# A change to a kernel

A Trainium2 kernel in raw Bass. Each change is traced through the code before it is run; then its result is given, and at the end why.

## The inputs

The reference program's inputs, by name, type and shape:

~~~text
x: float32 [8, 512, 512]
ctx_1024: float32 [8, 120, 512]
L0_xattn_Wk: float32 [512, 512]
L0_xattn_Wv: float32 [512, 512]
L0_xattn_bv: float32 [512]
L0_xattn_Wq: float32 [512, 512]
L0_xattn_bq: float32 [512]
L0_xattn_Wo: float32 [512, 512]
L0_xattn_bo: float32 [512]
L0_ffn_Wg: float32 [512, 8]
L0_ffn_bg: float32 [8]
L0_ffn_W1: float32 [8, 512, 512]
L0_ffn_b1: float32 [8, 512]
L0_ffn_W2: float32 [8, 512, 512]
L0_ffn_b2: float32 [8, 512]
~~~

## The kernel

This version passes the check below. Parts that the changes do not touch are left out, as marked.

~~~python
import concourse.bass as bass
from concourse import mybir
from contextlib import ExitStack
F32 = mybir.dt.float32
BF16 = mybir.dt.bfloat16
I32 = mybir.dt.int32
ALU = mybir.AluOpType
ACT = mybir.ActivationFunctionType
AX = mybir.AxisListType
P = 128
D = 512
C = D // P
B = 8
S = 512
K = 120
E = 8
T = B * S
EPS = 1e-5
SCALE = float(D) ** -0.5
NT = T // P
U = 8
G = 4
NTURN = NT // U
ROW = D + 4
SPAN = P + T
DUMMY = E * SPAN
NJ = (T + E * (P - 1)) // P
R = 3
NJTURN = NJ // R
OOB = T + 1
def need(eng, sem, value):
    if not (isinstance(value, int) and value <= 0):
        eng.wait_ge(sem, value)
def wait_apart(eng, sem, value, waits):
    if isinstance(value, int):
        return need(eng, sem, value)
    eng.wait_ge(sem, value)
    eng.sem_inc(waits, 1)
class Count:
    def __init__(self, sem, base=0):
        self.sem, self.base, self.n = sem, base, 0
    def inc(self, ins):
        self.n += 1
        return ins.then_inc(self.sem, 1)
    @property
    def value(self):
        return self.base + self.n
def is_tile(t):
    return not isinstance(t, int) or 0 <= t < NT
def build(nc, x, ctx_in, Wk, Wv, bv, Wq, bq, Wo, bo, Wg, bg, W1, b1, W2, b2, out):
    x_rows = x.rearrange("b s d -> (b s) d")
    out_rows = out.rearrange("b s d -> (b s) d")
    routed = nc.dram_tensor("routed_rows", (E * SPAN + P, ROW), F32, kind="Internal").ap()
    ctx = ExitStack()
    with ctx:
        def sb(name, shape, dt=F32):
            return ctx.enter_context(nc.sbuf_tensor(name, shape, dt))
        def sem(name):
            return ctx.enter_context(nc.semaphore(name))
# ... lines 60 to 63 left out
        work = sb("work", [P, U * ROW + 4 * D])
        key_bias = sb("key_bias", [1, B * P])
        val_gate = sb("value_gate_columns", [K, B * E])
        ident = sb("identity", [P, P])
        ones_f = sb("ones_f32", [P, P])
        ones_h = sb("ones_bf16", [P, P], BF16)
        before = sb("strictly_before", [P, P], BF16)
        wg_sb = sb("gate_weights", [P, C, E])
        bg_bc = sb("gate_bias", [P, E])
        gate_sum = sb("gate_weight_sums", [P, E])
        vg_bias = sb("value_gate_bias", [P, E])
        slot_base = sb("slot_base", [P, E])
        first_pick = sb("first_pick_rank", [P, E])
        half = sb("minus_half", [P, NT])
        brow12 = sb("bias_rows", [3 * C, P])
# ... lines 79 to 86 left out
        ve2 = sb("var_eps_x1", [P, U])
        rstd1 = sb("rstd_x", [P, NT])
        std1 = sb("std_x", [P, NT])
        negm1 = sb("neg_mean_x", [P, NT])
# ... lines 91 to 93 left out
        rinv = sb("row_sum_inverses", [P, U])
        za = sb("gate_from_x", [P, U, E])
        z = sb("gate_logits", [P, U, E])
        dm = sb("mean_difference", [P, G])
        zt = sb("gate_scratch", [P, G, E])
        zm = sb("gate_max", [P, G])
        pick = sb("expert_one_hot", [P, G, E], BF16)
        seen = sb("picks_seen", [P, G + 1, E], BF16)
        slot_f = sb("slot_float", [P, G])
        slot_i = sb("slot_index", [P, U], I32)
        cnt = sb("expert_counts", [P, E])
        ti = sb("tiles_int", [P, E], I32)
# ... lines 106 to 112 left out
        rows = work[:, 0:U * ROW].rearrange("p (u r) -> p u r", u=U)
# ... lines 114 to 122 left out
        wv_sb, wo_sb = (w_of[:, 6, m, :].rearrange("p (c n) -> p c n", c=C) for m in range(2))
# ... lines 124 to 126 left out
        bo_cb = w_of[:, 3, 0, D:2 * D].rearrange("p (c t) -> p c t", c=C)
# ... lines 128 to 131 left out
        def carve(n):
            at[0] += n
            return work[:, at[0] - n:at[0]]
# ... lines 135 to 141 left out
        bank = [ctx.enter_context(nc.psum_tensor(f"bank{n}", [P, D], F32)) for n in range(8)]
        ld = {n: sem(f"loaded_{n}") for n in ("wk", "wq", "ctx", "wv", "wo", "wg", "bias", "bo", "bg")}
# ... lines 144 to 146 left out
        consts = sem("constants_ready")
        pool_seq = sem("pool_sequence")
        dve_seq = sem("vector_sequence")
        pool_waits = sem("pool_waits_passed")
        dve_waits = sem("vector_waits_passed")
        pre_mm = sem("preparation_products")
        pre_act = sem("preparation_copies_act")
        pre_dve = sem("preparation_copies_dve")
# ... lines 155 to 166 left out
        pv_done = sem("values_mixed")
        x1_done = sem("x1_done")
        stats2 = sem("stats_of_x1")
        scal2 = sem("scales_of_x1")
        picked = sem("experts_picked")
        ranked = sem("ranks_done")
        slotted = sem("slots_ready")
        sent = [sem(f"rows_routed_{g}") for g in range(2)]
        counted = sem("experts_counted")
        tabled = sem("tile_table_ready")
        row_in = [sem(f"row_tile_loaded_{r}") for r in range(R)]
        xn2_ready = sem("xn2_ready")
# ... lines 179 to 187 left out
        out_done = sem("output_tile_ready")
        out_sent = [sem(f"output_sent_{r}") for r in range(R)]
        NCONST = 11
        jobs = (["dve"] + ["act"] * (C + 1 + B + C + C + 2 + 2 * C + 2) + ["dve"] * (3 + 2 * B))
        J_BIAS = 0
        J_KQ = 1
        J_U = J_KQ + C
        J_CTX = J_U + 1
        J_WOT = J_CTX + B
        J_OV = J_WOT + C
        J_WOG = J_OV + C
        J_WVG = J_WOG + 1
        J_KEYS = J_WVG + 1
        J_KB = J_KEYS + 2 * C
        J_VB = J_KB + 2
        J_VGB = J_VB + 1
        J_GSUM = J_VGB + 1
        J_VAL = J_GSUM + 1
        NJOBS = J_VAL + 2 * B
        assert NJOBS == len(jobs)
        def copied(eng, n):
            same = sum(1 for who in jobs[:n + 1] if who == jobs[n])
            eng.wait_ge(pre_act if jobs[n] == "act" else pre_dve, same)
        block = ctx.enter_context(nc.Block())
        @block.sync
        def _(sp):
            def chunked(w):
                return w.rearrange("(c p) n -> p c n", p=P)
            def load_expert(e):
                sp.dma_start(w_of[:, e, 0, :].rearrange("p (c n) -> p c n", c=C), chunked(W1[e])).then_inc(w_in, 16)
                sp.dma_start(w_of[:, e, 1, :].rearrange("p (c n) -> p c n", c=C), chunked(W2[e])).then_inc(w_in, 16)
# ... lines 219 to 232 left out
            def load_x(t, u):
                need(sp, x1_done, 2 * t - 2 * U + 2)
                sp.dma_start(xs[:, u, :], x_rows[bass.ds(t * P, P), :]).then_inc(x_in[u], 16)
# ... lines 236 to 263 left out
        def _(pool):
            seq = Count(pool_seq)
            def link(ins):
                seq.inc(ins)
                pool.wait_ge(pool_seq, seq.value)
            pool.sem_inc(res_ready, R)
            nc.gpsimd.memset(ones_f[:, :], 1.0).then_inc(consts, 1)
            nc.gpsimd.memset(ones_h[:, :], 1.0).then_inc(consts, 1)
            nc.gpsimd.memset(half[:, :], -0.5).then_inc(consts, 1)
            nc.gpsimd.memset(key_bias[:, :], 0.0).then_inc(consts, 1)
            nc.gpsimd.memset(seen[:, 0, :], 0.0).then_inc(consts, 1)
            link(nc.gpsimd.memset(ident[:, :], 0.0))
            nc.gpsimd.affine_select(out=ident[:, :], in_=ident[:, :], compare_op=ALU.not_equal, fill=1.0, base=0,
                                    pattern=[[-1, P]], channel_multiplier=1).then_inc(consts, 1)
            link(nc.gpsimd.memset(before[:, :], 1.0))
            nc.gpsimd.affine_select(out=before[:, :], in_=before[:, :], compare_op=ALU.is_gt, fill=0.0, base=0,
                                    pattern=[[1, P]], channel_multiplier=-1).then_inc(consts, 1)
            nc.gpsimd.iota(slot_base[:, :], pattern=[[SPAN, E]], base=P, channel_multiplier=0,
                           allow_small_or_imprecise_dtypes=True).then_inc(consts, 1)
            nc.gpsimd.iota(first_pick[:, :], pattern=[[-1, E]], base=E, channel_multiplier=0,
                           allow_small_or_imprecise_dtypes=True).then_inc(consts, 1)
            nc.gpsimd.iota(jota[:, :], pattern=[[1, NJ]], base=0, channel_multiplier=0,
                           allow_small_or_imprecise_dtypes=True).then_inc(consts, 1)
            nc.gpsimd.iota(eota[:, :], pattern=[[1, E]], base=0, channel_multiplier=0,
                           allow_small_or_imprecise_dtypes=True).then_inc(consts, 1)
# ... lines 289 to 300 left out
            nc.gpsimd.tensor_tensor(nmr1[:, :], negm1[:, :], rstd1[:, :], ALU.mult).then_inc(scal1, 1)
            nc.gpsimd.tensor_tensor(std1[:, :], ve1[:, :], rstd1[:, :], ALU.mult).then_inc(scal1, 1)
            def scale(c, n, g):
                gs = slice(G * g, G * (g + 1))
                wait_apart(pool, stats2, n + 1, pool_waits)
                c.inc(nc.gpsimd.tensor_scalar(ve2[:, gs], mv2[:, gs, 1], EPS, 1.0, ALU.add, ALU.mult))
                c.inc(nc.gpsimd.tensor_scalar(rows[:, gs, D], mv2[:, gs, 0], -1.0, 0.0, ALU.mult, ALU.add))
                wait_apart(pool, pool_seq, c.value, pool_waits)
                nc.gpsimd.tensor_tensor(rows[:, gs, D + 1], ve2[:, gs], half[:, 0:G], ALU.pow).then_inc(scal2, 1)
            def route(n, g):
                wait_apart(pool, slotted, n + 1, pool_waits)
                for j in range(G * g, G * (g + 1)):
                    pool.indirect_dma_start(routed, bass.IndirectOffsetOnAxis(ap=slot_i[:, j:j + 1], axis=0),
                                            rows[:, j, :], None).then_inc(sent[g], 16)
            def renumber(c, i, g):
                gs = slice(G * g, G * (g + 1))
                wait_apart(pool, sent[g], i * 16 * G + 16 * G, pool_waits)
                c.inc(nc.gpsimd.tensor_scalar(ids[:, gs], ids[:, gs], float(P * U), 1.0, ALU.add, ALU.mult))
                wait_apart(pool, pool_seq, c.value, pool_waits)
            per_turn = 2 * 3
            start = seq.value
            with pool.Fori(0, NTURN) as i:
                c = Count(pool_seq, start + i * per_turn)
# ... lines 324 to 329 left out
            def normalise(j, r, turn):
                wait_apart(pool, row_in[r], 16 * turn + 16, pool_waits)
                wait_apart(pool, tx2_done, j, pool_waits)
                nc.gpsimd.tensor_scalar(xn2, rrow[r][:, 0:D], rrow[r][:, D:D + 1], rrow[r][:, D + 1:D + 2],
                                        ALU.add, ALU.mult).then_inc(xn2_ready, 1)
                wait_apart(pool, out_sent[r], 16 * turn, pool_waits)
                ex = pool.value_load(table[0:1, 2, bass.ds(j, 1)], min_val=0, max_val=(E - 1) * D)
                nc.gpsimd.tensor_copy(out_id[:, r:r + 1], rrow[r][:, D + 2:D + 3].bitcast(I32))
                nc.gpsimd.tensor_tensor(res[r], rrow[r][:, 0:D], vals[:, bass.ds(ex, D)],
                                        ALU.add).then_inc(res_ready, 1)
            def send(j, r):
                wait_apart(pool, out_done, j + 1, pool_waits)
                pool.indirect_dma_start(out_rows, bass.IndirectOffsetOnAxis(ap=out_id[:, r:r + 1], axis=0),
                                        res[r], None, bounds_check=T - 1, oob_is_err=False).then_inc(out_sent[r], 16)
# ... lines 344 to 357 left out
        def _(act):
# ... lines 359 to 365 left out
            def copy(n, dst, src, scale=1.0):
                assert jobs[n] == "act"
                act.wait_ge(pre_mm, n + 1)
                nc.scalar.activation(dst, src, ACT.Copy, scale=scale).then_inc(pre_act, 1)
# ... lines 370 to 395 left out
            def normalise(t, j, turn):
                act.wait_ge(x_in[j], turn * 16 + 16)
                need(act, tx_done, t - 1)
                nc.scalar.activation(xn[j % 2], xs[:, j, :], ACT.Identity, bias=nmr1[:, bass.ds(t, 1)],
                                     scale=rstd1[:, bass.ds(t, 1)]).then_inc(xn_ready, 1)
            def xT(t, j):
                act.wait_ge(tx_done, t + 1)
                need(act, s_done, t)
                nc.scalar.activation(xnT, bank[0][:, :].rearrange("p (c t) -> p c t", c=C),
                                     ACT.Copy).then_inc(xT_done, 1)
            def exp(t, j):
                act.wait_ge(s_read, 2 * t + 2)
                need(act, pt_done, t - 1)
                nc.scalar.activation(prob[j % 2], bank[2 + j % 2][:, 0:K], ACT.Exp, bias=negmax[:, j:j + 1],
                                     accum_out=rowsum[:, j:j + 1]).then_inc(exp_done, 1)
            def pT(t, j):
                act.wait_ge(pt_done, t + 1)
                need(act, pv_done, t - 1)
                nc.scalar.activation(probT[j % 2], bank[4 + j % 2][0:K, 0:P], ACT.Copy).then_inc(pT_done, 1)
            def step(k, j, turn):
                if is_tile(k):
                    normalise(k, j, turn)
                    xT(k, j)
                if is_tile(k - 1):
                    exp(k - 1, (j - 1) % U)
                if is_tile(k - 2):
                    pT(k - 2, (j - 2) % U)
            act.wait_ge(scal1, 2)
            act.wait_ge(pre_mm, NJOBS)
            for k in range(U):
                step(k, k, 0)
            with act.Fori(1, NTURN) as i:
                for j in range(U):
                    step(i * U + j, j, i)
            for k in range(NT, NT + 3):
                step(k, k % U, NTURN)
            act.wait_ge(tabled, 1)
            act.wait_ge(sent[1], 16 * G * NTURN)
            def x2T_copy(j):
                act.wait_ge(tx2_done, j + 1)
                act.wait_ge(h_done, j)
                nc.scalar.activation(x2T, bank[0][:, :].rearrange("p (c t) -> p c t", c=C),
                                     ACT.Copy).then_inc(x2T_done, 1)
            def gelu(j):
                act.wait_ge(hb_done, j + 1)
                act.wait_ge(tg_done, j)
                nc.scalar.activation(gel, hid, ACT.Gelu).then_inc(g_done, 1)
            def gT_copy(j):
                act.wait_ge(tg_done, j + 1)
                act.wait_ge(y_done, j)
                nc.scalar.activation(gelT, bank[2][:, :].rearrange("p (c t) -> p c t", c=C),
                                     ACT.Copy).then_inc(gT_done, 1)
# ... lines 448 to 458 left out
        def _(dve):
            seq = Count(dve_seq)
            def link(ins):
                seq.inc(ins)
                dve.wait_ge(dve_seq, seq.value)
            def ready(n):
                assert jobs[n] == "dve"
                dve.wait_ge(pre_mm, n + 1)
            n = J_BIAS
            ready(n)
            nc.vector.tensor_copy(bcol[:, :], bank[n % 8][:, 0:3 * C]).then_inc(pre_dve, 1)
            dve.wait_ge(pre_dve, 1)
            link(nc.vector.tensor_copy(bv_bc, bcol[:, C:2 * C].unsqueeze(2).to_broadcast([P, C, P])))
            link(nc.vector.tensor_copy(bo_cb, bcol[:, 2 * C:3 * C].unsqueeze(2).to_broadcast([P, C, P])))
            for n in range(NT // G):
                dve.wait_ge(xg_in[n % 2], 16 * (n // 2 + 1))
                for u in range(G):
                    seq.inc(nc.vector.bn_stats(stats[:, u, :], xs[:, G * (n % 2) + u, :]))
                dve.wait_ge(dve_seq, seq.value)
                for u in range(G):
                    nc.vector.bn_aggr(mv1[:, G * n + u, :], stats[:, u, :]).then_inc(stats1, 1)
                dve.wait_ge(stats1, G * (n + 1))
            dve.wait_ge(ld["wg"], 16)
            keys4 = keys[:, :].rearrange("p (b c k) -> p b c k", b=B, c=C)
            for c in range(C):
                link(nc.vector.tensor_copy(keys4[:, :, c, K:P], wg_sb[:, c:c + 1, :].to_broadcast([P, B, E])))
            n = J_VB
            ready(n)
            dve.wait_ge(ld["bo"], 16)
            nc.vector.tensor_tensor(val_bias, bank[n % 8][:, :], bo_bc, ALU.add).then_inc(pre_dve, 1)
            for n, dst in ((J_VGB, vg_bias), (J_GSUM, gate_sum)):
                ready(n)
                nc.vector.tensor_copy(dst[:, :], bank[n % 8][:, 0:E]).then_inc(pre_dve, 1)
            dve.wait_ge(pre_dve, 4)
            for b in range(B):
                n = J_VAL + 2 * b
# ... lines 495 to 499 left out
                nc.vector.tensor_tensor(val_gate[:, E * b:E * (b + 1)], bank[n % 8][0:K, 0:E], vg_bias[0:K, :],
                                        ALU.add).then_inc(pre_dve, 1)
            dve.wait_ge(ld["bg"], 16)
            dve.wait_ge(scal1, 2)
            def done(c):
                wait_apart(dve, dve_seq, c.value, dve_waits)
            def pick_experts(c, n, g):
                gs = slice(G * g, G * (g + 1))
                def link(ins):
                    c.inc(ins)
                    dve.wait_ge(dve_seq, c.value)
                def over_e(a):
                    return a.unsqueeze(2).to_broadcast([P, G, E])
                def over_t(a):
                    return a.unsqueeze(1).to_broadcast([P, G, E])
                dve.wait_ge(scal2, n + 1)
                link(nc.vector.tensor_tensor(dm[:, :], rows[:, gs, D], negm1[:, bass.ds(n * G, G)], ALU.subtract))
                link(nc.vector.tensor_tensor(zt[:, :, :], over_t(gate_sum[:, :]), over_e(dm[:, :]), ALU.mult))
                link(nc.vector.tensor_tensor(zt[:, :, :], zt[:, :, :], z[:, gs, :], ALU.add))
                link(nc.vector.tensor_tensor(zt[:, :, :], zt[:, :, :], over_e(rows[:, gs, D + 1]), ALU.mult))
                link(nc.vector.tensor_tensor(zt[:, :, :], zt[:, :, :], over_t(bg_bc[:, :]), ALU.add))
                link(nc.vector.tensor_reduce(zm[:, :], zt[:, :, :], AX.X, ALU.max))
                link(nc.vector.tensor_tensor(zt[:, :, :], zt[:, :, :], over_e(zm[:, :]), ALU.is_equal))
                link(nc.vector.tensor_tensor(zt[:, :, :], zt[:, :, :], over_t(first_pick[:, :]), ALU.mult))
                link(nc.vector.tensor_reduce(zm[:, :], zt[:, :, :], AX.X, ALU.max))
                link(nc.vector.tensor_tensor(pick[:, :, :], over_t(first_pick[:, :]), over_e(zm[:, :]), ALU.is_equal))
                for q in range(G):
                    ins = nc.vector.tensor_tensor(seen[:, q + 1, :], seen[:, q, :], pick[:, q, :], ALU.add)
                    if q < G - 1:
                        link(ins)
                    else:
                        ins.then_inc(picked, 1)
            def place(c, n, g):
                gs = slice(G * g, G * (g + 1))
                def link(ins):
                    c.inc(ins)
                    dve.wait_ge(dve_seq, c.value)
                dve.wait_ge(ranked, n + 1)
                link(nc.vector.tensor_tensor(zt[:, :, :], bank[1][:, 0:G * E].rearrange("p (t e) -> p t e", t=G),
                                             slot_base[:, :].unsqueeze(1).to_broadcast([P, G, E]), ALU.add))
                link(nc.vector.tensor_tensor(zt[:, :, :], zt[:, :, :], pick[:, :, :], ALU.mult))
                link(nc.vector.tensor_reduce(slot_f[:, :], zt[:, :, :], AX.X, ALU.add))
                link(nc.vector.tensor_copy(seen[:, 0, :], seen[:, G, :]))
                nc.vector.tensor_copy(slot_i[:, gs], slot_f[:, :]).then_inc(slotted, 1)
            def read_scores(t, j):
                dve.wait_ge(s_done, t + 1)
                nc.vector.tensor_scalar(za[:, j, :], bank[2 + j % 2][:, K:P], std1[:, bass.ds(t, 1)], None,
                                        ALU.mult).then_inc(s_read, 1)
                nc.vector.tensor_reduce(negmax[:, j:j + 1], bank[2 + j % 2][:, 0:K], AX.X, ALU.max,
                                        negate=True).then_inc(s_read, 1)
            def mixed(c, t, j, turn):
                dve.wait_ge(exp_done, t + 1)
                c.inc(nc.vector.reciprocal(rinv[:, j:j + 1], rowsum[:, j:j + 1]))
                dve.wait_ge(dve_seq, c.value)
                dve.wait_ge(pv_done, t + 1)
                nc.vector.scalar_tensor_tensor(z[:, j, :], bank[4 + j % 2][:, P:P + E], rinv[:, j:j + 1],
                                               za[:, j, :], ALU.mult, ALU.add).then_inc(x1_done, 1)
                need(dve, sent[j // G], 16 * G * turn)
                nc.vector.scalar_tensor_tensor(rows[:, j, 0:D], bank[6 + j % 2][:, :], rinv[:, j:j + 1],
                                               xs[:, j, :], ALU.mult, ALU.add).then_inc(x1_done, 1)
                dve.wait_ge(x1_done, 2 * t + 2)
                c.inc(nc.vector.bn_stats(stats[:, j, :], rows[:, j, 0:D]))
                done(c)
                ins = nc.vector.bn_aggr(mv2[:, j, :], stats[:, j, :])
                if j % G == G - 1:
                    ins.then_inc(stats2, 1)
                else:
                    c.inc(ins)
            def step(c, k, j, turn):
                if is_tile(k - 1):
                    read_scores(k - 1, (j - 1) % U)
                if is_tile(k - 3):
                    mixed(c, k - 3, (j - 3) % U, turn if j >= 3 else turn - 1)
                if j % G == G - 1 and is_tile(k - 7):
                    pick_experts(c, 2 * turn + (j - 7) // G, (j - 7) // G % 2)
                if j % G == 0 and is_tile(k - 8):
                    place(c, 2 * turn + (j - 8) // G, (j - 8) // G % 2)
            for k in range(U):
                step(seq, k, k, 0)
            per_turn = U + 2 * U - 2 + 2 * (10 + G - 1 + 4)
            start = seq.value
            with dve.Fori(1, NTURN) as i:
                c = Count(dve_seq, start + i * per_turn - per_turn)
                for j in range(U):
                    step(c, i * U + j, j, i)
                assert c.n == per_turn, c.n
            c = Count(dve_seq, start + (NTURN - 1) * per_turn)
            for k in range(NT, NT + U + 1):
                step(c, k, k % U, k // U)
            def link(ins):
                c.inc(ins)
                dve.wait_ge(dve_seq, c.value)
            dve.wait_ge(counted, 1)
            link(nc.vector.tensor_copy(cnt[:, :], bank[0][:, 0:E]))
            link(nc.vector.tensor_scalar(ti[:, :], cnt[:, :], float(P - 1), None, ALU.add))
            link(nc.vector.tensor_single_scalar(ti[:, :], ti[:, :], P.bit_length() - 1, ALU.arith_shift_right))
            link(nc.vector.tensor_copy(cum[:, 0, :], ti[:, :]))
# ... lines 597 to 621 left out
            def bias(j):
                ex = dve.value_load(table[0:1, 2, bass.ds(j, 1)], min_val=0, max_val=(E - 1) * D)
                dve.wait_ge(h_done, j + 1)
                dve.wait_ge(g_done, j)
                nc.vector.tensor_tensor(hid, bank[1][:, :], keys[:, bass.ds(ex, D)], ALU.add).then_inc(hb_done, 1)
            def finish(j, r):
                dve.wait_ge(y_done, j + 1)
                dve.wait_ge(res_ready, j + 1 + R)
                nc.vector.tensor_tensor(res[r], bank[3][:, :], res[r], ALU.add).then_inc(out_done, 1)
# ... lines 631 to 641 left out
        def _(pe):
            mm = nc.tensor.matmul
            pe.wait_ge(consts, NCONST)
            def free(n):
                if n >= 8:
                    copied(pe, n - 8)
            pe.wait_ge(ld["bias"], 48)
            n = J_BIAS
            nc.tensor.transpose(bank[n % 8][:, 0:3 * C], brow12[:, :], ident[0:3 * C, 0:3 * C]).then_inc(pre_mm, 1)
            pe.wait_ge(ld["wk"], 16)
            pe.wait_ge(ld["wq"], 16)
            for k in range(C):
                n = J_KQ + k
# ... lines 655 to 685 left out
            for k in range(C):
                n = J_OV + k
                free(n)
                for e in range(C):
                    last = mm(bank[n % 8][:, :], wv_sb[:, e, P * k:P * (k + 1)], woT[:, e, :],
                              start=(e == 0), stop=(e == C - 1))
                last.then_inc(pre_mm, 1)
            pe.wait_ge(ld["wg"], 16)
            n = J_WOG
            free(n)
            for c in range(C):
                for e in range(C):
                    last = mm(bank[n % 8][:, E * c:E * (c + 1)], wo_sb[:, e, P * c:P * (c + 1)], wg_sb[:, e, :],
                              start=(e == 0), stop=(e == C - 1))
            last.then_inc(pre_mm, 1)
            n = J_WVG
            free(n)
# ... lines 703 to 736 left out
            for e in range(C):
                mm(bank[n % 8][:, 0:E], bv_bc[:, e, :], wo_gate[:, e, :], start=(e == 0), stop=False)
            for e in range(C):
                last = mm(bank[n % 8][:, 0:E], bo_cb[:, e, :], wg_sb[:, e, :], start=False, stop=(e == C - 1))
            last.then_inc(pre_mm, 1)
            n = J_GSUM
            free(n)
            for e in range(C):
                last = mm(bank[n % 8][:, 0:E], ones_f[:, :], wg_sb[:, e, :], start=(e == 0), stop=(e == C - 1))
            last.then_inc(pre_mm, 1)
            for k in range(C):
                copied(pe, J_OV + k)
# ... lines 749 to 759 left out
            def transpose_x(t, j):
                pe.wait_ge(xn_ready, t + 1)
                need(pe, xT_done, t)
                for c in range(C):
                    last = nc.tensor.transpose(bank[0][:, P * c:P * (c + 1)], xn[j % 2][:, P * c:P * (c + 1)],
                                               ident[:, :])
                last.then_inc(tx_done, 1)
            def scores(t, j, b):
                pe.wait_ge(xT_done, t + 1)
                for c in range(C):
                    mm(bank[2 + j % 2][:, 0:P], xnT[:, c, :], keys[:, bass.ds((b * C + c) * P, P)],
                       start=(c == 0), stop=False)
                mm(bank[2 + j % 2][:, 0:P], ones_f[0:1, :], key_bias[:, bass.ds(b * P, P)],
                   start=False, stop=True).then_inc(s_done, 1)
            def transpose_p(t, j):
                pe.wait_ge(exp_done, t + 1)
                need(pe, x1_done, 2 * t - 3)
                nc.tensor.transpose(bank[4 + j % 2][0:K, 0:P], prob[j % 2], ident[:, :]).then_inc(pt_done, 1)
            def mix(t, j, b):
                pe.wait_ge(pT_done, t + 1)
                need(pe, x1_done, 2 * t - 2)
                mm(bank[4 + j % 2][:, P:P + E], probT[j % 2], val_gate[:, bass.ds(b * E, E)], start=True, stop=True)
                mm(bank[6 + j % 2][:, :], probT[j % 2], vals[0:K, bass.ds(b * D, D)], start=True, stop=True)\
                    .then_inc(pv_done, 1)
            def rank(n):
                pe.wait_ge(picked, n + 1)
                o = bank[1][:, 0:G * E]
                mm(o, before[:, :], pick[:, :, :].rearrange("p t e -> p (t e)"), start=True, stop=False)
                mm(o, ones_h[:, :], seen[:, 0:G, :].rearrange("p t e -> p (t e)"), start=False, stop=True)\
                    .then_inc(ranked, 1)
            def step(k, j, turn):
                if is_tile(k):
                    transpose_x(k, j)
                if is_tile(k - 1):
                    scores(k - 1, (j - 1) % U, 2 * turn + (j - 1) // G)
                if is_tile(k - 2):
                    transpose_p(k - 2, (j - 2) % U)
                if is_tile(k - 3):
                    mix(k - 3, (j - 3) % U, 2 * turn + (j - 3) // G)
                if j % G == G - 1 and is_tile(k - 7):
                    rank(2 * turn + (j - 7) // G)
            for k in range(U):
                step(k, k, 0)
            with pe.Fori(1, NTURN) as i:
                for j in range(U):
                    step(i * U + j, j, i)
            for k in range(NT, NT + U):
                step(k, k % U, k // U)
            pe.wait_ge(slotted, 2 * NTURN)
            mm(bank[0][:, 0:E], ones_h[:, :], seen[:, 0, :], start=True, stop=True).then_inc(counted, 1)
            pe.wait_ge(tabled, 1)
            pe.wait_ge(w_in, 16 * 2 * E)
            def transpose_x2(j):
                pe.wait_ge(xn2_ready, j + 1)
                pe.wait_ge(x2T_done, j)
                for c in range(C):
                    last = nc.tensor.transpose(bank[0][:, P * c:P * (c + 1)], xn2[:, P * c:P * (c + 1)], ident[:, :])
                last.then_inc(tx2_done, 1)
            def up(j, ex):
                pe.wait_ge(x2T_done, j + 1)
                pe.wait_ge(hb_done, j)
                for c in range(C):
                    last = mm(bank[1][:, :], x2T[:, c, :], wall[:, bass.ds(ex + c * D, D)],
                              start=(c == 0), stop=(c == C - 1))
                last.then_inc(h_done, 1)
            def transpose_g(j):
                pe.wait_ge(g_done, j + 1)
                pe.wait_ge(gT_done, j)
                for c in range(C):
                    last = nc.tensor.transpose(bank[2][:, P * c:P * (c + 1)], gel[:, P * c:P * (c + 1)], ident[:, :])
                last.then_inc(tg_done, 1)
            def down(j, ex):
                pe.wait_ge(gT_done, j + 1)
                pe.wait_ge(out_done, j)
                for c in range(C):
                    last = mm(bank[3][:, :], gelT[:, c, :], wall[:, bass.ds(ex + (C + c) * D, D)],
                              start=(c == 0), stop=(c == C - 1))
                last.then_inc(y_done, 1)
            def expert(j):
                return pe.value_load(table[0:1, 1, bass.ds(j, 1)], min_val=0, max_val=(E - 1) * 2 * C * D)
# ... lines 840 to 852 left out
_INS = ["x", "ctx_1024", "L0_xattn_Wk", "L0_xattn_Wv", "L0_xattn_bv", "L0_xattn_Wq", "L0_xattn_bq", "L0_xattn_Wo",
        "L0_xattn_bo", "L0_ffn_Wg", "L0_ffn_bg", "L0_ffn_W1", "L0_ffn_b1", "L0_ffn_W2", "L0_ffn_b2"]
def kernel(**inputs):
# ... lines 856 to 860 left out
    for name in _INS:
        a = np.ascontiguousarray(inputs[name])
        arrays[f"in_{name}"] = a
        args.append(nc.dram_tensor(f"in_{name}", a.shape, mybir.dt.from_np(a.dtype), kind="ExternalInput").ap())
    args.append(nc.dram_tensor("out_x", (B, S, D), F32, kind="ExternalOutput").ap())
# ... lines 866 to 869 left out
~~~

## The check

Each version is built for the chip and then run in the instruction-level simulator with its race detector on. The run must end, and the outputs must be finite and agree with the reference within bounds. A version can fail by a data race, a semaphore race, a deadlock, NaN or inf, wrong values, a read of memory that it has not written, or a refusal by the build. The simulator fills memory that was never written with NaN and refuses most reads of bytes that still belong to an earlier tile.

## Change 1, to the kernel above

~~~diff
--- before.py
+++ after.py
@@ -2,7 +2,7 @@
 from concourse import mybir
 from contextlib import ExitStack
 F32 = mybir.dt.float32
-BF16 = mybir.dt.bfloat16
+F16 = mybir.dt.float16
 I32 = mybir.dt.int32
 ALU = mybir.AluOpType
 ACT = mybir.ActivationFunctionType
@@ -66,13 +66,13 @@
         val_gate = sb("value_gate_columns", [K, B * E])
         ident = sb("identity", [P, P])
         ones_f = sb("ones_f32", [P, P])
-        ones_h = sb("ones_bf16", [P, P], BF16)
-        before = sb("strictly_before", [P, P], BF16)
+        ones_h = sb("ones_f16", [P, P], F16)
+        before = sb("strictly_before", [P, P], F16)
         wg_sb = sb("gate_weights", [P, C, E])
         bg_bc = sb("gate_bias", [P, E])
-        gate_sum = sb("gate_weight_sums", [P, E])
+        wg_mid = sb("gate_weights_centred", [P, C, E])
         vg_bias = sb("value_gate_bias", [P, E])
-        slot_base = sb("slot_base", [P, E])
+        base_row = sb("expert_base_rows", [P, E])
         first_pick = sb("first_pick_rank", [P, E])
         half = sb("minus_half", [P, NT])
         brow12 = sb("bias_rows", [3 * C, P])
@@ -94,12 +94,13 @@
         rinv = sb("row_sum_inverses", [P, U])
         za = sb("gate_from_x", [P, U, E])
         z = sb("gate_logits", [P, U, E])
-        dm = sb("mean_difference", [P, G])
+        zs = sb("gate_logits_scaled", [P, G, E])
+        zl = sb("gate_logits_biased", [P, G, E])
         zt = sb("gate_scratch", [P, G, E])
         zm = sb("gate_max", [P, G])
-        pick = sb("expert_one_hot", [P, G, E], BF16)
-        seen = sb("picks_seen", [P, G + 1, E], BF16)
-        slot_f = sb("slot_float", [P, G])
+        pick = sb("expert_one_hot", [P, G, E], F16)
+        picks = sb("group_picks", [P, E], F16)
+        seen = sb("picks_seen", [P, 2, E], F16)
         slot_i = sb("slot_index", [P, U], I32)
         cnt = sb("expert_counts", [P, E])
         ti = sb("tiles_int", [P, E], I32)
@@ -167,11 +168,12 @@
         pv_done = sem("values_mixed")
         x1_done = sem("x1_done")
         stats2 = sem("stats_of_x1")
-        scal2 = sem("scales_of_x1")
+        scal2 = sem("logits_ready")
         picked = sem("experts_picked")
         ranked = sem("ranks_done")
         slotted = sem("slots_ready")
         sent = [sem(f"rows_routed_{g}") for g in range(2)]
+        pairs_counted = sem("picks_all_seen")
         counted = sem("experts_counted")
         tabled = sem("tile_table_ready")
         row_in = [sem(f"row_tile_loaded_{r}") for r in range(R)]
@@ -188,9 +190,10 @@
         out_done = sem("output_tile_ready")
         out_sent = [sem(f"output_sent_{r}") for r in range(R)]
         NCONST = 11
-        jobs = (["dve"] + ["act"] * (C + 1 + B + C + C + 2 + 2 * C + 2) + ["dve"] * (3 + 2 * B))
+        jobs = (["dve"] + ["dve"] + ["act"] * (C + 1 + B + C + C + 2 + 2 * C + 2) + ["dve"] * (2 + 2 * B))
         J_BIAS = 0
-        J_KQ = 1
+        J_GSUM = 1
+        J_KQ = 2
         J_U = J_KQ + C
         J_CTX = J_U + 1
         J_WOT = J_CTX + B
@@ -201,8 +204,7 @@
         J_KB = J_KEYS + 2 * C
         J_VB = J_KB + 2
         J_VGB = J_VB + 1
-        J_GSUM = J_VGB + 1
-        J_VAL = J_GSUM + 1
+        J_VAL = J_VGB + 1
         NJOBS = J_VAL + 2 * B
         assert NJOBS == len(jobs)
         def copied(eng, n):
@@ -271,14 +273,15 @@
             nc.gpsimd.memset(ones_h[:, :], 1.0).then_inc(consts, 1)
             nc.gpsimd.memset(half[:, :], -0.5).then_inc(consts, 1)
             nc.gpsimd.memset(key_bias[:, :], 0.0).then_inc(consts, 1)
-            nc.gpsimd.memset(seen[:, 0, :], 0.0).then_inc(consts, 1)
+            nc.gpsimd.iota(seen[:, 0, :], pattern=[[SPAN // P, E]], base=1, channel_multiplier=0,
+                           allow_small_or_imprecise_dtypes=True).then_inc(consts, 1)
             link(nc.gpsimd.memset(ident[:, :], 0.0))
             nc.gpsimd.affine_select(out=ident[:, :], in_=ident[:, :], compare_op=ALU.not_equal, fill=1.0, base=0,
                                     pattern=[[-1, P]], channel_multiplier=1).then_inc(consts, 1)
             link(nc.gpsimd.memset(before[:, :], 1.0))
             nc.gpsimd.affine_select(out=before[:, :], in_=before[:, :], compare_op=ALU.is_gt, fill=0.0, base=0,
                                     pattern=[[1, P]], channel_multiplier=-1).then_inc(consts, 1)
-            nc.gpsimd.iota(slot_base[:, :], pattern=[[SPAN, E]], base=P, channel_multiplier=0,
+            nc.gpsimd.iota(base_row[:, :], pattern=[[SPAN, E]], base=P, channel_multiplier=0,
                            allow_small_or_imprecise_dtypes=True).then_inc(consts, 1)
             nc.gpsimd.iota(first_pick[:, :], pattern=[[-1, E]], base=E, channel_multiplier=0,
                            allow_small_or_imprecise_dtypes=True).then_inc(consts, 1)
@@ -304,9 +307,16 @@
                 gs = slice(G * g, G * (g + 1))
                 wait_apart(pool, stats2, n + 1, pool_waits)
                 c.inc(nc.gpsimd.tensor_scalar(ve2[:, gs], mv2[:, gs, 1], EPS, 1.0, ALU.add, ALU.mult))
+                wait_apart(pool, pool_seq, c.value, pool_waits)
+                c.inc(nc.gpsimd.tensor_tensor(rows[:, gs, D + 1], ve2[:, gs], half[:, 0:G], ALU.pow))
+                wait_apart(pool, pool_seq, c.value, pool_waits)
+                c.inc(nc.gpsimd.tensor_tensor(zs[:, :, :], z[:, gs, :],
+                                              rows[:, gs, D + 1].unsqueeze(2).to_broadcast([P, G, E]), ALU.mult))
+                wait_apart(pool, pool_seq, c.value, pool_waits)
+                nc.gpsimd.tensor_tensor(zl[:, :, :], zs[:, :, :], bg_bc[:, :].unsqueeze(1).to_broadcast([P, G, E]),
+                                        ALU.add).then_inc(scal2, 1)
                 c.inc(nc.gpsimd.tensor_scalar(rows[:, gs, D], mv2[:, gs, 0], -1.0, 0.0, ALU.mult, ALU.add))
                 wait_apart(pool, pool_seq, c.value, pool_waits)
-                nc.gpsimd.tensor_tensor(rows[:, gs, D + 1], ve2[:, gs], half[:, 0:G], ALU.pow).then_inc(scal2, 1)
             def route(n, g):
                 wait_apart(pool, slotted, n + 1, pool_waits)
                 for j in range(G * g, G * (g + 1)):
@@ -317,7 +327,8 @@
                 wait_apart(pool, sent[g], i * 16 * G + 16 * G, pool_waits)
                 c.inc(nc.gpsimd.tensor_scalar(ids[:, gs], ids[:, gs], float(P * U), 1.0, ALU.add, ALU.mult))
                 wait_apart(pool, pool_seq, c.value, pool_waits)
-            per_turn = 2 * 3
+            pool.wait_ge(ld["bg"], 16)
+            per_turn = 2 * 5
             start = seq.value
             with pool.Fori(0, NTURN) as i:
                 c = Count(pool_seq, start + i * per_turn)
@@ -413,8 +424,9 @@
                 need(act, pv_done, t - 1)
                 nc.scalar.activation(probT[j % 2], bank[4 + j % 2][0:K, 0:P], ACT.Copy).then_inc(pT_done, 1)
             def step(k, j, turn):
+                if is_tile(k + 1):
+                    normalise(k + 1, (j + 1) % U, turn + (j + 1) // U)
                 if is_tile(k):
-                    normalise(k, j, turn)
                     xT(k, j)
                 if is_tile(k - 1):
                     exp(k - 1, (j - 1) % U)
@@ -422,13 +434,13 @@
                     pT(k - 2, (j - 2) % U)
             act.wait_ge(scal1, 2)
             act.wait_ge(pre_mm, NJOBS)
-            for k in range(U):
-                step(k, k, 0)
+            for k in range(-1, U - 1):
+                step(k, k % U, k // U)
             with act.Fori(1, NTURN) as i:
                 for j in range(U):
-                    step(i * U + j, j, i)
-            for k in range(NT, NT + 3):
-                step(k, k % U, NTURN)
+                    step(i * U + j - 1, (j - 1) % U, i + (j - 1) // U)
+            for k in range(NT - 1, NT + 3):
+                step(k, k % U, k // U)
             act.wait_ge(tabled, 1)
             act.wait_ge(sent[1], 16 * G * NTURN)
             def x2T_copy(j):
@@ -470,6 +482,11 @@
             dve.wait_ge(pre_dve, 1)
             link(nc.vector.tensor_copy(bv_bc, bcol[:, C:2 * C].unsqueeze(2).to_broadcast([P, C, P])))
             link(nc.vector.tensor_copy(bo_cb, bcol[:, 2 * C:3 * C].unsqueeze(2).to_broadcast([P, C, P])))
+            n = J_GSUM
+            ready(n)
+            dve.wait_ge(ld["wg"], 16)
+            nc.vector.scalar_tensor_tensor(wg_mid[:, :, :], bank[n % 8][:, 0:C * E].rearrange("p (c e) -> p c e", c=C),
+                                           -1.0 / D, wg_sb[:, :, :], ALU.mult, ALU.add).then_inc(pre_dve, 1)
             for n in range(NT // G):
                 dve.wait_ge(xg_in[n % 2], 16 * (n // 2 + 1))
                 for u in range(G):
@@ -478,17 +495,17 @@
                 for u in range(G):
                     nc.vector.bn_aggr(mv1[:, G * n + u, :], stats[:, u, :]).then_inc(stats1, 1)
                 dve.wait_ge(stats1, G * (n + 1))
-            dve.wait_ge(ld["wg"], 16)
+            dve.wait_ge(pre_dve, 2)
             keys4 = keys[:, :].rearrange("p (b c k) -> p b c k", b=B, c=C)
             for c in range(C):
-                link(nc.vector.tensor_copy(keys4[:, :, c, K:P], wg_sb[:, c:c + 1, :].to_broadcast([P, B, E])))
+                link(nc.vector.tensor_copy(keys4[:, :, c, K:P], wg_mid[:, c:c + 1, :].to_broadcast([P, B, E])))
             n = J_VB
             ready(n)
             dve.wait_ge(ld["bo"], 16)
             nc.vector.tensor_tensor(val_bias, bank[n % 8][:, :], bo_bc, ALU.add).then_inc(pre_dve, 1)
-            for n, dst in ((J_VGB, vg_bias), (J_GSUM, gate_sum)):
-                ready(n)
-                nc.vector.tensor_copy(dst[:, :], bank[n % 8][:, 0:E]).then_inc(pre_dve, 1)
+            n = J_VGB
+            ready(n)
+            nc.vector.tensor_copy(vg_bias[:, :], bank[n % 8][:, 0:E]).then_inc(pre_dve, 1)
             dve.wait_ge(pre_dve, 4)
             for b in range(B):
                 n = J_VAL + 2 * b
@@ -504,7 +521,6 @@
             def done(c):
                 wait_apart(dve, dve_seq, c.value, dve_waits)
             def pick_experts(c, n, g):
-                gs = slice(G * g, G * (g + 1))
                 def link(ins):
                     c.inc(ins)
                     dve.wait_ge(dve_seq, c.value)
@@ -513,22 +529,12 @@
                 def over_t(a):
                     return a.unsqueeze(1).to_broadcast([P, G, E])
                 dve.wait_ge(scal2, n + 1)
-                link(nc.vector.tensor_tensor(dm[:, :], rows[:, gs, D], negm1[:, bass.ds(n * G, G)], ALU.subtract))
-                link(nc.vector.tensor_tensor(zt[:, :, :], over_t(gate_sum[:, :]), over_e(dm[:, :]), ALU.mult))
-                link(nc.vector.tensor_tensor(zt[:, :, :], zt[:, :, :], z[:, gs, :], ALU.add))
-                link(nc.vector.tensor_tensor(zt[:, :, :], zt[:, :, :], over_e(rows[:, gs, D + 1]), ALU.mult))
-                link(nc.vector.tensor_tensor(zt[:, :, :], zt[:, :, :], over_t(bg_bc[:, :]), ALU.add))
-                link(nc.vector.tensor_reduce(zm[:, :], zt[:, :, :], AX.X, ALU.max))
-                link(nc.vector.tensor_tensor(zt[:, :, :], zt[:, :, :], over_e(zm[:, :]), ALU.is_equal))
+                link(nc.vector.tensor_reduce(zm[:, :], zl[:, :, :], AX.X, ALU.max))
+                link(nc.vector.tensor_tensor(zt[:, :, :], zl[:, :, :], over_e(zm[:, :]), ALU.is_equal))
                 link(nc.vector.tensor_tensor(zt[:, :, :], zt[:, :, :], over_t(first_pick[:, :]), ALU.mult))
                 link(nc.vector.tensor_reduce(zm[:, :], zt[:, :, :], AX.X, ALU.max))
-                link(nc.vector.tensor_tensor(pick[:, :, :], over_t(first_pick[:, :]), over_e(zm[:, :]), ALU.is_equal))
-                for q in range(G):
-                    ins = nc.vector.tensor_tensor(seen[:, q + 1, :], seen[:, q, :], pick[:, q, :], ALU.add)
-                    if q < G - 1:
-                        link(ins)
-                    else:
-                        ins.then_inc(picked, 1)
+                nc.vector.tensor_tensor(pick[:, :, :], over_t(first_pick[:, :]), over_e(zm[:, :]),
+                                        ALU.is_equal).then_inc(picked, 1)
             def place(c, n, g):
                 gs = slice(G * g, G * (g + 1))
                 def link(ins):
@@ -536,11 +542,12 @@
                     dve.wait_ge(dve_seq, c.value)
                 dve.wait_ge(ranked, n + 1)
                 link(nc.vector.tensor_tensor(zt[:, :, :], bank[1][:, 0:G * E].rearrange("p (t e) -> p t e", t=G),
-                                             slot_base[:, :].unsqueeze(1).to_broadcast([P, G, E]), ALU.add))
-                link(nc.vector.tensor_tensor(zt[:, :, :], zt[:, :, :], pick[:, :, :], ALU.mult))
-                link(nc.vector.tensor_reduce(slot_f[:, :], zt[:, :, :], AX.X, ALU.add))
-                link(nc.vector.tensor_copy(seen[:, 0, :], seen[:, G, :]))
-                nc.vector.tensor_copy(slot_i[:, gs], slot_f[:, :]).then_inc(slotted, 1)
+                                             pick[:, :, :], ALU.mult))
+                with nc.allow_low_precision(reason="row numbers and counts below 64 are exact"):
+                    nc.vector.tensor_reduce(slot_i[:, gs], zt[:, :, :], AX.X, ALU.add).then_inc(slotted, 1)
+                    link(nc.vector.tensor_reduce(picks[:, :], pick[:, :, :].rearrange("p t e -> p e t"), AX.X,
+                                                 ALU.add))
+                link(nc.vector.tensor_tensor(seen[:, 1 - g, :], seen[:, g, :], picks[:, :], ALU.add))
             def read_scores(t, j):
                 dve.wait_ge(s_done, t + 1)
                 nc.vector.tensor_scalar(za[:, j, :], bank[2 + j % 2][:, K:P], std1[:, bass.ds(t, 1)], None,
@@ -566,17 +573,17 @@
                 else:
                     c.inc(ins)
             def step(c, k, j, turn):
+                if j % G == 1 and is_tile(k - 9):
+                    place(c, 2 * turn + (j - 9) // G, (j - 9) // G % 2)
                 if is_tile(k - 1):
                     read_scores(k - 1, (j - 1) % U)
                 if is_tile(k - 3):
                     mixed(c, k - 3, (j - 3) % U, turn if j >= 3 else turn - 1)
                 if j % G == G - 1 and is_tile(k - 7):
                     pick_experts(c, 2 * turn + (j - 7) // G, (j - 7) // G % 2)
-                if j % G == 0 and is_tile(k - 8):
-                    place(c, 2 * turn + (j - 8) // G, (j - 8) // G % 2)
             for k in range(U):
                 step(seq, k, k, 0)
-            per_turn = U + 2 * U - 2 + 2 * (10 + G - 1 + 4)
+            per_turn = U + 2 * U - 2 + 2 * (4 + 3)
             start = seq.value
             with dve.Fori(1, NTURN) as i:
                 c = Count(dve_seq, start + i * per_turn - per_turn)
@@ -584,13 +591,14 @@
                     step(c, i * U + j, j, i)
                 assert c.n == per_turn, c.n
             c = Count(dve_seq, start + (NTURN - 1) * per_turn)
-            for k in range(NT, NT + U + 1):
+            for k in range(NT, NT + U):
                 step(c, k, k % U, k // U)
             def link(ins):
                 c.inc(ins)
                 dve.wait_ge(dve_seq, c.value)
+            nc.vector.engine_nop().then_inc(pairs_counted, 1)
             dve.wait_ge(counted, 1)
-            link(nc.vector.tensor_copy(cnt[:, :], bank[0][:, 0:E]))
+            link(nc.vector.tensor_tensor(cnt[:, :], bank[1][:, 0:E], base_row[:, :], ALU.subtract))
             link(nc.vector.tensor_scalar(ti[:, :], cnt[:, :], float(P - 1), None, ALU.add))
             link(nc.vector.tensor_single_scalar(ti[:, :], ti[:, :], P.bit_length() - 1, ALU.arith_shift_right))
             link(nc.vector.tensor_copy(cum[:, 0, :], ti[:, :]))
@@ -648,6 +656,12 @@
             pe.wait_ge(ld["bias"], 48)
             n = J_BIAS
             nc.tensor.transpose(bank[n % 8][:, 0:3 * C], brow12[:, :], ident[0:3 * C, 0:3 * C]).then_inc(pre_mm, 1)
+            pe.wait_ge(ld["wg"], 16)
+            n = J_GSUM
+            for c in range(C):
+                for e in range(C):
+                    last = mm(bank[n % 8][:, E * c:E * (c + 1)], ones_f[:, :], wg_sb[:, e, :], start=(e == 0), stop=(e == C - 1))
+            last.then_inc(pre_mm, 1)
             pe.wait_ge(ld["wk"], 16)
             pe.wait_ge(ld["wq"], 16)
             for k in range(C):
@@ -690,12 +704,12 @@
                     last = mm(bank[n % 8][:, :], wv_sb[:, e, P * k:P * (k + 1)], woT[:, e, :],
                               start=(e == 0), stop=(e == C - 1))
                 last.then_inc(pre_mm, 1)
-            pe.wait_ge(ld["wg"], 16)
             n = J_WOG
             free(n)
+            copied(pe, J_GSUM)
             for c in range(C):
                 for e in range(C):
-                    last = mm(bank[n % 8][:, E * c:E * (c + 1)], wo_sb[:, e, P * c:P * (c + 1)], wg_sb[:, e, :],
+                    last = mm(bank[n % 8][:, E * c:E * (c + 1)], wo_sb[:, e, P * c:P * (c + 1)], wg_mid[:, e, :],
                               start=(e == 0), stop=(e == C - 1))
             last.then_inc(pre_mm, 1)
             n = J_WVG
@@ -737,12 +751,7 @@
             for e in range(C):
                 mm(bank[n % 8][:, 0:E], bv_bc[:, e, :], wo_gate[:, e, :], start=(e == 0), stop=False)
             for e in range(C):
-                last = mm(bank[n % 8][:, 0:E], bo_cb[:, e, :], wg_sb[:, e, :], start=False, stop=(e == C - 1))
-            last.then_inc(pre_mm, 1)
-            n = J_GSUM
-            free(n)
-            for e in range(C):
-                last = mm(bank[n % 8][:, 0:E], ones_f[:, :], wg_sb[:, e, :], start=(e == 0), stop=(e == C - 1))
+                last = mm(bank[n % 8][:, 0:E], bo_cb[:, e, :], wg_mid[:, e, :], start=False, stop=(e == C - 1))
             last.then_inc(pre_mm, 1)
             for k in range(C):
                 copied(pe, J_OV + k)
@@ -781,11 +790,14 @@
                 mm(bank[4 + j % 2][:, P:P + E], probT[j % 2], val_gate[:, bass.ds(b * E, E)], start=True, stop=True)
                 mm(bank[6 + j % 2][:, :], probT[j % 2], vals[0:K, bass.ds(b * D, D)], start=True, stop=True)\
                     .then_inc(pv_done, 1)
-            def rank(n):
+            def rank(n, g):
                 pe.wait_ge(picked, n + 1)
                 o = bank[1][:, 0:G * E]
                 mm(o, before[:, :], pick[:, :, :].rearrange("p t e -> p (t e)"), start=True, stop=False)
-                mm(o, ones_h[:, :], seen[:, 0:G, :].rearrange("p t e -> p (t e)"), start=False, stop=True)\
+                for q in range(G - 1):
+                    mm(bank[1][:, E * (q + 1):E * G], ones_h[:, :], pick[:, q:q + 1, :].to_broadcast([P, G - 1 - q, E]),
+                       start=False, stop=False)
+                mm(o, ones_h[:, :], seen[:, g:g + 1, :].to_broadcast([P, G, E]), start=False, stop=True)\
                     .then_inc(ranked, 1)
             def step(k, j, turn):
                 if is_tile(k):
@@ -796,8 +808,8 @@
                     transpose_p(k - 2, (j - 2) % U)
                 if is_tile(k - 3):
                     mix(k - 3, (j - 3) % U, 2 * turn + (j - 3) // G)
-                if j % G == G - 1 and is_tile(k - 7):
-                    rank(2 * turn + (j - 7) // G)
+                if j % G == 0 and is_tile(k - 8):
+                    rank(2 * turn + (j - 8) // G, (j - 8) // G % 2)
             for k in range(U):
                 step(k, k, 0)
             with pe.Fori(1, NTURN) as i:
@@ -805,8 +817,8 @@
                     step(i * U + j, j, i)
             for k in range(NT, NT + U):
                 step(k, k % U, k // U)
-            pe.wait_ge(slotted, 2 * NTURN)
-            mm(bank[0][:, 0:E], ones_h[:, :], seen[:, 0, :], start=True, stop=True).then_inc(counted, 1)
+            pe.wait_ge(pairs_counted, 1)
+            mm(bank[1][:, 0:E], ones_h[:, :], seen[:, 0, :], start=True, stop=True).then_inc(counted, 1)
             pe.wait_ge(tabled, 1)
             pe.wait_ge(w_in, 16 * 2 * E)
             def transpose_x2(j):
~~~

### Trace

1. The diff, in order.
 - `BF16` becomes `F16`; `ones_h`, `before`, `pick`, `seen` become fp16.
 - `gate_sum` becomes `wg_mid` [P, C, E]; `slot_base` becomes `base_row`; `dm` and `slot_f` go; `zs`, `zl`, `picks` come; `seen` shrinks to [P, 2, E].
 - Semaphore `pairs_counted` is added.
 - `jobs`: J_GSUM moves to index 1, on "dve".
 - Pool: `seen[:, 0, :]` gets an iota, `scale` grows, `per_turn` is 10, and a wait on `ld["bg"]` is added.
 - Act: `normalise` runs one tile ahead.
 - DVE: `wg_mid` is made, `pick_experts` and `place` are shortened, `place` moves to j % 4 == 1, an `engine_nop` is added, and `cnt` comes from bank 1.
 - PE: new GSUM products, `wg_mid` operands, `rank` with more products, and the count in bank 1.

2. Job numbering. The old list was 1 dve, then C+1+B+C+C+2+2C+2 = 4+1+8+4+4+2+8+2 = 33 act, then 19 dve, 53 in all. The new list is 2 + 33 + 18 = 53. J_KQ = 2 and J_VB = 2+4+1+8+4+4+1+1+8+2 = 35, the first trailing dve job. VB is 35, VGB is 36, VAL starts at 37, and 37+16 = 53, so the assert holds. Bank n % 8 is derived from n on both sides. GSUM uses bank 1, and the first other user of bank 1 is job 9, whose `free(9)` waits on job 1: `same` counts dve jobs up to index 1, so pre_dve >= 2. Job 8 waits for pre_dve >= 1. Can that be met by other increments? The DVE increments pre_dve for BIAS, then waits `pre_dve, 1`, then GSUM, so the order is fixed. The left-out preparation products use names, as the visible ones do.

3. PE order at GSUM. `pre_mm` is counted in job order: BIAS 1, GSUM 2, KQ next. `ready(1)` waits pre_mm >= 2. The wait on `ld["wg"]` now stands before `ld["wk"]`. The load of wg is issued in unseen lines; if wg's load depended on PE progress it would hang, but a plain weight load has no printed dependency of that kind. The product writes E columns at a time in four groups, each `start=(e == 0)`, one after the other in bank 1; each finishes before the next starts. Clearing bits does not erase data. All four chunks get the column sums over all 512 rows, broadcast through `ones_f`. `wg_mid = sum * (-1/D) + wg`, the centred weights. One input is PSUM and one is SBUF, which is legal.

4. Does centring replace the mean term? Formerly the logit was (x1·wg + (−mean2 − (−mean1))·gate_sum)·rstd + bg. Gate columns in the keys acted on normalised x, scaled by `std1`, giving (x − mean1)·wg. With `wg_mid`, a constant shift is annihilated, so (x − mean1)·wg_mid = x·wg_mid. The attention part goes through J_WOG with `wg_mid`, and through J_VGB with `bv_bc·wo_gate + bo_cb·wg_mid`. The sum is x1·wg_mid = (x1 − mean2)·wg, so the `dm` correction is not needed. The value products' gate (J_WVG) uses the `wo_gate` copy, hence centred too. Every visible gate use of `wg_sb` is replaced.

5. Waits for `wg_mid` readers. DVE: `wait_ge(pre_dve, 2)` stands before the keys4 copies, so the same-engine read-after-write is closed. PE: `copied(pe, J_GSUM)` precedes WOG. For `bo_cb·wg_mid` PE is later in program order. Is `ld["wg"]` still waited by DVE before reading `wg_sb`? Yes, `dve.wait_ge(ld["wg"], 16)`. Then `pre_dve` reaches 4 after VB (3) and VGB (4): matches `dve.wait_ge(pre_dve, 4)`. `bo_cb` lies in w_of slot 3, as before.

 Could the DVE and PE deadlock? DVE waits after BIAS for GSUM, which PE issues directly after BIAS. No cycle.

6. Pool constants. The number of `consts` increments stays 11: the memset of `seen` became an iota with one increment. Counted: ones_f, ones_h, half, key_bias, seen, ident, before, base_row, first_pick, jota, eota = 11. The iota pattern is [[SPAN // P, E]], base 1. SPAN = 128+4096 = 4224, and /128 = 33. Values are 1, 34, ..., 232, exact in fp16. Summed over 128 partitions by `ones_h`: 128 + 4224e, equal to the old `slot_base` value. `seen` later holds base plus that partition's picks: at most 232 + 32 = 264, integers below 2048 are exact in fp16; bf16 would have failed above 256, which explains the dtype. Products accumulate in fp32.

7. `scale` on Pool. First it increments c for ve2, waits, pow (c), waits, zs (c), waits, then zl with `scal2`, then rows[D] (c), waits. That is 4 c increments: ve2, pow, zs, rows D. With `renumber`'s one, 5 per group, and `per_turn = 2 * 5`. The old count was 2+1 = 3. Good. `wait_apart` takes `c.value`; inside the loop it is a loop expression.

 Question: are all cross-engine orders kept? `z` is written by DVE in `mixed` with x1_done; the later stats2 increment comes from a bn_aggr after `wait_ge(x1_done, 2t+2)`. That covers tile j = 3 or 7 and, by earlier waits, the preceding tiles. mv2 of j = 0..2 is ordered by `done(c)` only for bn_stats; the bn_aggr increments of earlier tiles are in c, and the next `done` covers them. stats2 therefore implies the group's z and mv2. `rows[:, gs, D]` is now written after `scal2`. Who reads it? Formerly DVE's dm; now only the routing DMA. The same queue issues `route` after the trailing `wait_apart(pool, pool_seq, c.value)`, so it has completed.

 `zl` overwrite: group n+1's zl write must follow DVE's reading of zl in pick_experts(n). stats2 n+2 comes from `mixed` four tiles later; pick_experts(n) runs in the same step as mixed at j%4==3 for tile k−3. At k=7: mixed(4), then pick_experts(0). At k=10: mixed(7) raises stats2 to 2. The zl reads in pick_experts use `link`, which waits, so they finish before. `zs` is Pool only, with waits. But zl's own completion before zs of the next group: zl reads zs, and the next scale's zs write waits on the next stats2, which follows pick_experts and therefore scal2. Closed.

 `z[:, gs]` overwrite by DVE next turn: mixed for tile j+8 comes after pick_experts waited scal2 n+1, which follows zs. Closed. `ve2` likewise.

 `rows[:, gs, D]` and `D+1` overwrites next turn against routing DMA reads: the Pool's next `scale` of that group follows `stats2`, whose `mixed` needed `sent[j // G] >= 16*G*turn`; the `renumber` on Pool also waits for sent. The old code relied on the same semaphore.

8. Pool's `bg_bc` read: `pool.wait_ge(ld["bg"], 16)` before the loop. Pool tensor_tensor reads SBUF only; broadcast operands are ordinary patterns. The pow with `half` is as before.

9. Act `step`. The prologue runs k = −1..6. k=−1: `normalise(0, 0, -1 + 1)`: j = 7, (7+1)//8 = 1, turn k//U = −1, giving 0. k=6: normalise(7,7,0). Loop i, j=0: k = 8i−1, j = 7, turn i−1; normalise(8i, 0, i). j=7: k=8i+6, normalise(8i+7, 7, i). Epilogue starts at k = 31 : NT=32, is_tile(32) false; xT(31), exp(30), pT(29). It ends at k=34 with pT(32) excluded, since range(31,35) gives pT(29..31) at k = 31..33. All are covered once. In the loop `is_tile` of an expression returns True, so k+1, k, k−1, k−2 all run; from k=7 upwards these are valid.

 `need(act, tx_done, t - 1)` for xn[j%2]: tile t overwrites t−2, whose transpose gives tx_done = t−1. Right. normalise(t+1) now precedes xT(t): it waits tx_done >= t, PE's transpose_x(t−1), which needs xT_done >= t−1: xT(t−2), already issued, and its completion is needed. PE transpose_x(t) needs xT_done t: xT(t−1), earlier on Act. No cycle. `x_in[j]` for tile t+1: load_x waits x1_done 2(t+1)−14, mixed(t−7), long done. No cycle.

10. PE/DVE steps with the moved rank and place. PE step k: transpose_x(k), scores(k−1), transpose_p(k−2), mix(k−3), and rank at j%4==0 for tile k−8. k=8: rank(2*1 + 0 = 2 + (0−8)//4 = −2) = 0, g = −2 % 2 = 0. k=12: j=4, (4−8)//4 = −1, n=1, g=1. Last in range(32, 40): k=32: n=6; k=36: n=7. In the prologue k<8 gives is_tile false. In the loop is_tile is always True: j=0 at i=1: k−8 = 0 is valid. All 8 ranks are done.

 place: j%4==1, k=9: j=1, 2*1+(1−9)//4 = 0, g=0. k=13: n=1. In the loop i=1..3: n=0..5. Epilogue range(32,40): k=33 n=6, k=37 n=7. Range shortened by one, since the last place is at 37. pick_experts: k=7 (n=0) in the prologue; j=7 gives 0+0 = 0; loop to k=31 n=6; k=35: j=3, turn 4, 8+(−4)//4 = 7. All 8.

 DVE order: pick(0) at k=7, place(0) at the start of k=9, pick(1) at k=11. The `pick` buffer is overwritten at pick(1), after place(0), which waited on `ranked`, so PE's reading is over; place's own reads are covered by its link waits.

11. DVE count: prologue: mixed for k = 3..7 and pick(0), on `seq`. The loop per turn: mixed 8 × (reciprocal + bn_stats) = 16, plus bn_aggr 6, plus 2×(4 + place's 3). `place` increments c: mult link, picks reduce link, seen link = 3. `pick_experts` links: max, equal, mult, max = 4. Formula U + 2U − 2 = 22, and 16 + 6 = 22. 22+14 = 36, and the assert matches.

 Base: start is the value after the prologue; loop i has base start + (i−1)·36. Epilogue base start + 3·36 with NTURN = 4. Right.

12. `place`'s internal ordering. The slot_i reduce runs after the zt link; then the picks reduce is linked, waiting for its own completion. slot_i's reduce increments `slotted`, and is not waited by DVE. Next zt write: pick_experts(n+1), second op, after several links; does anything order the slot_i read of zt before it? DVE completes in order on its queue, and the picks reduce behind it was waited for; the simulator's race detector was satisfied formerly by similar pattern: `slot_i` copy read slot_f and was unwaited while slot_f was rewritten next place. A waited later instruction on the strict FIFO implies the earlier completed; the same reasoning covers `za` writes before the `z` op.

 slot_i overwritten next turn against the indirect DMA: place(n+2) writes slot_i[gs]. It now stands at k=17 for g=0, where mixed for tiles 8.. waited `sent[0] >= 64*turn` first. Closed. Also the DMA of group g: sent waits for slotted, route(0) after k=9. mixed(8) at k=11 needs sent[0] >= 64, and place(0) at k=9 precedes it. For g=1: mixed(12) at k=15 needs sent[1] >= 64 from route(1), and place(1) is at k=13. Pool order (left out in part) must issue route before a scale that depends on later steps. stats2 for group 2 is at k=14 on DVE, after place(1) at 13. The loop in Pool is not printed, so an order such as scale(n), route(n), or scale, route(n−1), renumber cannot be judged beyond: DVE's mixed(8) at k=11 needs route(0), and scale(1)'s stats2 comes at k=10, after place(0). Both orders progress.

13. PSUM use. `rank(n)` writes bank 1; place(n) reads it. rank(n+1) waits picked n+2, issued by DVE after place(n)'s links. No other user of bank 1 in the loop. Formerly rank came before place similarly. Accumulation: first `before` product, start=True, covers columns 0:32 of all partitions. Then for q = 0..2, columns 8(q+1):32 add picks of q broadcast over 3−q tiles; then seen. The result for tile q, expert e: rank within the tile, plus earlier tiles' picks, plus seen. Correct. The moving operands with a zero-step middle dimension are [P, n, E] against outputs [P, n·E]: element counts 24, 16, 8 and, for `seen`, 32. For q=2, [P,1,8] is fine. `to_broadcast` on a [P,1,E] slice is used for keys4 too. fp16 with fp16 operands is consistent.

 Does `stop=False` followed by `start=False` over partial columns obey the bits? Bits of all 32 columns were set by the first product, so they add.

14. `seen` ping-pong. place(n) writes seen[1−g] = seen[g] + picks. g alternates 0,1,...; place(7), g=1, writes seen[0]. rank(n) reads seen[g] after picked n+1, which follows place(n−1)'s linked write. The write of seen[1−g] against PE's read of that half in rank(n−1): place(n) waited ranked n+1. Good. seen[:,1] is first written at place(0), before rank(1).

 The initial seen[0] iota is read by DVE at place(0): ordered by ranked, since PE waited consts. `first_pick` and `base_row` are likewise ordered through PE chains.

 fp16 reduce output `picks` and int32 `slot_i` stand under `allow_low_precision`. slot values up to 33k+ are exact in fp32 and converted on write to int32. Does the accumulate happen in fp32? VectorE computes in fp32 internally, so yes. picks over "p e t" has innermost step E, legal.

15. Tail. `engine_nop().then_inc(pairs_counted, 1)` follows the linked seen write of place(7), so all DVE work there has completed. PE then writes bank 1 columns 0:8; place(7)'s reading is done. `counted` gives base + counts; `cnt = bank1 − base_row`. Base in PSUM is 128 + 4224e, as base_row. cnt is exact. Is bank 0 now only unused there? Yes. The next bank 1 writer is `up(0)`, after `tabled`, which lies behind cnt. Removed PE wait `slotted, 2*NTURN`: place(7)'s slotted precedes the nop in DVE order, and its reads of bank 1 precede linked ones.

 `tabled` on Act then `sent[1] >= 16*G*NTURN`: unchanged. `sent[0]` is presumably waited by unseen lines.

 Step k=38,39 in DVE: k−3 = 35 is no tile; nothing is lost by the range ending at 39.

16. Semaphore waits near the nop: `engine_nop` reaches the engine, as the Trainium skill says of `ENGINE_NOP` on VectorE, so an attached increment is a completion one; in any case the preceding link already waited.

17. PSUM collisions in the shared preparation: J_GSUM in bank 1, read by DVE after pre_mm >= 2; job 9 waits for the copy. Main loop: `act.wait_ge(pre_mm, NJOBS)` is kept. PE's final preparation waits are partly left out; the trailing VAL jobs are still dve and `copied` counts them from `jobs`. A hard-coded count there would concern dve totals: 1+19 = 20 formerly, 2+18 = 20 now, and act still 33.

18. Space: `wg_mid` 128 B against 32 B, `zs` and `zl` +256 B, `picks` +16 B, less dm, slot_f and part of seen; growth is about 0.3 KB. The total cannot be formed.

19. Weighing. Every printed count, bank turn-over and dependency closes. The riskiest new access is bank 1 at the count; the linked `seen` write before `engine_nop().then_inc(pairs_counted, 1)` closes it. The next is the fp16 `seen` starting at base rows, exact up to 264. Remaining risk lies in the left-out Pool loop order, and in tie-sensitive expert picks under the new rounding. The forecast is a pass.

Verdict before the run: it passes the check (chance of passing: 80 in 100).

### Result

The version passed the check.

## Why change 1 passed

A near version failed with a data race:

~~~text
RaceCondition: Single-core race (core 0)
READ(work) without proper synchronization with prior op WRITE(work) which is Pool instruction #41, but this READ is only synchronized with Pool instructions through #40. The current op is SDMA packets on SWDGE queue 0 (qPoolDynamic) engines 0,1,2,3,4,5,6,7,8,9,10,11,12,13,14,15 (#9 on engine 0).
[cut]
~~~

From that version to this one:

~~~diff
--- before.py
+++ after.py
@@ -317,4 +317,5 @@
                                         ALU.add).then_inc(scal2, 1)
                 c.inc(nc.gpsimd.tensor_scalar(rows[:, gs, D], mv2[:, gs, 0], -1.0, 0.0, ALU.mult, ALU.add))
+                wait_apart(pool, pool_seq, c.value, pool_waits)
             def route(n, g):
                 wait_apart(pool, slotted, n + 1, pool_waits)
~~~

The fragile place is the routing DMA's read of `rows[:, j, :]`, which includes column D. After the change, `scale` writes `rows[:, gs, D]` after the `zl` operation that carries `.then_inc(scal2, 1)`. The chain from `scal2` through `picked` and `ranked` to `slotted` therefore says nothing about that later write. The line `wait_apart(pool, pool_seq, c.value, pool_waits)` after it does: its `c.inc` is counted, so Pool cannot issue the DMA before the write completes. `route(n)` must follow `scale(n)` on Pool, because `slotted` depends on that scale's `scal2`.

The near version lacks exactly this line. Its message reports a SWDGE read of `work` synchronized only through Pool instruction #40, while #41 wrote it. `rows` is a view of `work`; likely #41 is the column-D `tensor_scalar` and #40 the `zl` operation, though the message names no line.

In the kernel before the change, column D was written and waited for before the `pow` that raised `scal2`, so `slotted` covered it.

The deciding rule is the skill's: a Pool instruction's completion gates what waits on its semaphore; it does not hold back the next Pool instruction. The SDMA engines wait on none; the issuing sequencer waits before dispatch. The printed code and the message agree with it.

On a chip. No chip run of this version is shown, and a pass in the simulator leaves that open.

The trace in hindsight. Step 7 decided it: only the routing DMA still reads column D, and the trailing wait completes the write before `route`. Its recount also holds: four counted operations in `scale` plus one in `renumber` give 5 per group, `2 * 5` per turn. One formula in step 4 is false: before the change `z` held x1·wg − mean1·gate_sum, because `za` came from normalised x, so the old logit before scaling was that plus (mean1 − mean2)·gate_sum, not x1·wg plus it. Step 4's conclusion, that `wg_mid` gives (x1 − mean2)·wg without `dm`, still holds.

Step 19 ranks `seen` and bank 1 as riskiest; the near run showed the column-D write to be a place that breaks. Step 12 left the Pool order open, yet `route` waiting on `slotted` already forces `scale(n)` first; the pass settles that the unseen loop progresses. Steps 3, 4, 15 and 17 lean partly on left-out loads, products or waits. The pass also settles step 19's doubt about rounding in expert picks, for the inputs checked.

To carry over. When a write is moved behind the instruction whose semaphore a later DMA's wait chain depends on, check that a wait or an explicit drain covers the write's completion before the issuing engine starts that DMA, even if both are on Pool.
